# A change to a kernel

A Trainium2 kernel in raw Bass. Each change is traced through the code before it is run; then its result is given, and at the end why.

## The inputs

From the reference program:

~~~python
kernel_name = 'mk_xattn_seq_d4_seqx_r8_43d06f'
~~~

The reference program's inputs, by name, type and shape:

~~~text
x: float32 [32, 64, 256]
ctx_2048: float32 [32, 64, 256]
mask_Bx1xSxS2_ff0: float32 [32, 1, 64, 64]
mask_1x1xSxS2_fc1: float32 [1, 1, 64, 64]
mask_Bx1xSxS2_ff1: float32 [32, 1, 64, 64]
L0_xattn_ln1_scale: float32 [256]
L0_xattn_ln1_offset: float32 [256]
L0_xattn_wq1: float32 [256, 2048]
L0_xattn_bq1: float32 [2048]
L0_xattn_wk1: float32 [256, 2048]
L0_xattn_bk1: float32 [2048]
L0_xattn_wv1: float32 [256, 2048]
L0_xattn_bv1: float32 [2048]
L0_xattn_wo1: float32 [2048, 256]
L0_xattn_bo1: float32 [256]
L0_xattn_bias_k1: float32 [1, 1, 16, 128]
L0_xattn_bias_v1: float32 [1, 1, 16, 128]
L0_xattn_ln2_scale: float32 [256]
L0_xattn_ln2_offset: float32 [256]
L0_xattn_wq2: float32 [256, 2048]
L0_xattn_bq2: float32 [2048]
L0_xattn_wk2: float32 [256, 2048]
L0_xattn_bk2: float32 [2048]
L0_xattn_wv2: float32 [256, 2048]
L0_xattn_bv2: float32 [2048]
L0_xattn_wo2: float32 [2048, 256]
L0_xattn_bo2: float32 [256]
L0_xattn_bias_k2: float32 [1, 1, 16, 128]
L0_xattn_bias_v2: float32 [1, 1, 16, 128]
L0_xattn_ln_mlp_scale: float32 [256]
L0_xattn_ln_mlp_offset: float32 [256]
L0_xattn_w_fc1: float32 [256, 1024]
L0_xattn_b_fc1: float32 [1024]
L0_xattn_w_fc2: float32 [1024, 256]
L0_xattn_b_fc2: float32 [256]
L1_xattn_Wq: float32 [256, 256]
L1_xattn_bq: float32 [256]
L1_xattn_Wk: float32 [256, 64]
L1_xattn_bk: float32 [64]
L1_xattn_Wv: float32 [256, 64]
L1_xattn_bv: float32 [64]
L1_xattn_Wo: float32 [256, 256]
L1_xattn_bo: float32 [256]
L1_xattn_gamma: float32 [256]
L1_xattn_beta: float32 [256]
L2_xattn_Wn: float32 [64, 64]
L2_xattn_bn: float32 [64]
L2_xattn_Wm: float32 [64, 64]
L2_xattn_bm: float32 [64]
L2_xattn_Wl: float32 [64, 64]
L2_xattn_bl: float32 [64]
L2_xattn_Wo: float32 [64, 64]
L2_xattn_bo: float32 [64]
L3_xattn_ln1_s: float32 [256]
L3_xattn_ln1_b: float32 [256]
L3_xattn_w_qkv: float32 [256, 768]
L3_xattn_b_qkv: float32 [768]
L3_xattn_w_ao: float32 [256, 256]
L3_xattn_b_ao: float32 [256]
L3_xattn_ln2_s: float32 [256]
L3_xattn_ln2_b: float32 [256]
L3_xattn_w_q: float32 [256, 256]
L3_xattn_b_q: float32 [256]
L3_xattn_w_kv: float32 [256, 512]
L3_xattn_b_kv: float32 [512]
L3_xattn_w_co: float32 [256, 256]
L3_xattn_b_co: float32 [256]
L3_xattn_ln3_s: float32 [256]
L3_xattn_ln3_b: float32 [256]
L3_xattn_w1: float32 [256, 1024]
L3_xattn_b1: float32 [1024]
L3_xattn_w2: float32 [1024, 256]
L3_xattn_b2: float32 [256]
~~~

## The kernel

This version passes the check below. Parts that the changes do not touch are left out, as marked.

~~~python
from contextlib import ExitStack
import numpy as np
import concourse.bass as bass
from concourse import mybir
F32 = mybir.dt.float32
F32R = mybir.dt.float32r
ALU = mybir.AluOpType
ACT = mybir.ActivationFunctionType
AX = mybir.AxisListType.X
P = 128
BATCH, SEQ, D = 32, 64, 256
TOK = BATCH * SEQ
NT = TOK // P
GT = 4
NG = NT // GT
GN = GT * P
CH = D // P
HB = P // SEQ
CROSSED_CONTEXT = True
class Chip:
# ... lines 21 to 25 left out
        self.one = self.sb("one", [P, 1])
        self.ctx_moments = self.sb("ctx_moments", [P, NT, 2])
        self.x_stats = self.sb("x_stats", [P, NT, 6])
        self.x_moments = self.sb("x_moments", [P, NT, 2])
        self.ctx_inverse = self.sb("ctx_inverse", [P, NT])
        self.minus_half = self.sb("minus_half", [P, 1])
        self.ctx_hi = self.sb("ctx_hi", [P, CH, TOK], F32R)
        self.ctx_lo = self.sb("ctx_lo", [P, CH, TOK], F32R)
        self.h_hi = self.sb("h_hi", [P, CH, TOK], F32R)
        self.h_lo = self.sb("h_lo", [P, CH, TOK], F32R)
    def sb(self, name, shape, dtype=F32, stack=None):
        return (stack or self.stack).enter_context(self.nc.sbuf_tensor(name, shape, dtype))
    def ps(self, name, shape, stack):
        return stack.enter_context(self.nc.psum_tensor(name, shape, F32))
    def sem(self, name):
        self.stage_sems.append(self.nc.alloc_semaphore(name=name))
        return self.stage_sems[-1]
# ... lines 43 to 48 left out
def measure(chip, dve, t):
    return dve.bn_stats(tile_of(chip.x_stats, t), tile_of(chip.x, t))
# ... lines 51 to 67 left out
def columns(vector):
    return vector.rearrange("(c p) -> p c", p=P)
def load(chip):
    nc, I = chip.nc, chip.inputs
    with ExitStack() as stack:
        rows = chip.sb("ctx_rows", [P, NT, D], F32, stack)
        turned = [chip.ps(f"ctx_turned{g}", [P, CH, GN], stack) for g in range(NG)]
        whole = [chip.sb(f"ctx_whole{i}", [P, CH, GN], F32, stack) for i in range(2)]
        whole_done = chip.sem("ctx_whole_done")
# ... lines 77 to 85 left out
            def _(sp):
                for g in range(NG):
                    sp.dma_start(rows[:, g * GT:(g + 1) * GT, :],
                                 ctx_rows[:, g * GT:(g + 1) * GT, :]).then_inc(rows_in[g], 16)
                for g in range(NG):
                    sp.dma_start(chip.x[:, g * GT:(g + 1) * GT, :], x_rows[:, g * GT:(g + 1) * GT, :]).then_inc(x_in[g], 16)
            @block.gpsimd
            def _(pool):
                pool.memset(chip.one[:], 1.0)
                pool.memset(chip.minus_half[:], -0.5)
                pool.memset(chip.ident[:], 0.0).then_inc(ident_set, 1)
                pool.wait_ge(ident_set, 1)
                pool.affine_select(out=chip.ident[:], in_=chip.ident[:], compare_op=ALU.not_equal, fill=1.0,
                                   base=0, pattern=[[-1, P]], channel_multiplier=1).then_inc(ident_set, 1)
                for g in range(NG):
                    for c in range(CH):
                        pool.wait_ge(whole_done, CH * g + c + 1)
                        pool.tensor_tensor(chip.ctx_lo[:, c, g * GN:(g + 1) * GN], whole[g % 2][:, c, :],
                                           chip.ctx_hi[:, c, g * GN:(g + 1) * GN].bitcast(F32), ALU.subtract).then_inc(lo_done, 1)
            @block.tensor
            def _(pe):
                pe.wait_ge(ident_set, 2)
                for g in range(NG):
                    pe.wait_ge(rows_in[g], 16)
                    for c in range(CH):
                        crossed = turned[g][:, c, :].rearrange("p (m b a k) -> p m a b k", b=HB, a=2, k=SEQ)
                        for j in range(GT):
                            last = pe.transpose(crossed[:, j // 2, j % 2, :, :],
                                                rows[:, g * GT + j, c * P:(c + 1) * P], chip.ident[:])
                        last.then_inc(ctx_turned, 1)
            @block.scalar
            def _(act):
                for g in range(NG):
                    for c in range(CH):
                        act.wait_ge(ctx_turned, CH * g + c + 1)
                        act.activation(chip.ctx_hi[:, c, g * GN:(g + 1) * GN], turned[g][:, c, :],
                                       ACT.Copy).then_inc(hi_done, 1)
                        if g >= 2:
                            act.wait_ge(lo_done, (g - 2) * CH + c + 1)
                        act.activation(whole[g % 2][:, c, :], turned[g][:, c, :], ACT.Copy).then_inc(whole_done, 1)
# ... lines 126 to 138 left out
def turn_input(chip, tag, scale=None, offset=None, beside=None, bare=False):
    nc = chip.nc
    scaled_norm = scale is not None
    norm = scaled_norm or bare
    beside = beside or {}
    with ExitStack() as stack:
        def sb(name, shape, dtype=F32):
            return chip.sb(f"{tag}_{name}", shape, dtype, stack)
        def sem(name):
            return chip.sem(f"{tag}_{name}")
        spread, inverse = sb("spread", [P, NT]), sb("inverse", [P, NT])
        rows = sb("rows", [P, NT, D]) if norm else chip.x
        TB = 3
        whole = [sb(f"whole{b}", [P, CH, GN]) for b in range(2)]
        gain = sb("gain", [P, 2, CH])
        turned = [chip.ps(f"{tag}_turned{b}", [P, CH, GN], stack) for b in range(TB)]
        gain_in, gathered, spread_done, inverse_done, rows_done, turned_done, hi_done, whole_done, lo_done = (
            sem(s) for s in ("gain_in", "gathered", "spread_done", "inverse_done", "rows_done", "turned_done",
                             "hi_done", "whole_done", "lo_done"))
        with nc.Block() as block:
            @block.sync
            def _(sp):
                if scaled_norm:
                    sp.dma_start(gain[:, 0, :], columns(scale), allow_slow_non_contiguous=True).then_inc(gain_in, 16)
                    sp.dma_start(gain[:, 1, :], columns(offset), allow_slow_non_contiguous=True).then_inc(gain_in, 16)
                if "sync" in beside:
                    beside["sync"](sp)
                if scaled_norm:
                    sp.wait_ge(gain_in, 32)
            @block.gpsimd
            def _(pool):
                if norm:
                    invert_spread(chip, pool, 1e-5, spread, inverse, gathered, spread_done, inverse_done)
                if "gpsimd" in beside:
                    beside["gpsimd"](pool)
# ... lines 174 to 207 left out
            def _(dve):
# ... lines 209 to 213 left out
                if norm:
                    gather_moments(chip, dve, gathered)
                    for t in range(NT):
                        if t % GT == 0:
                            dve.wait_ge(inverse_done, t // GT + 1)
                        dve.tensor_scalar(rows[:, t, :], chip.x[:, t, :], chip.x_moments[:, t, 0:1], inverse[:, t:t + 1],
                                          ALU.subtract, ALU.mult).then_inc(rows_done, 1)
                for g in range(NG):
# ... lines 222 to 235 stand in the diff
    SCALE = 1.0 / float(np.sqrt(np.float32(K)))
    I = chip.inputs
    wt = {k: I[f"L0_xattn_{k}{n}"] for k in ("wq", "wk", "wv", "wo", "bq", "bk", "bv", "bo", "bias_k", "bias_v")}
# ... lines 239 to 242 left out
    HP = 2
    ITEMS = HP * NG
    PASSES = H // HP
    with ExitStack() as keep:
# ... lines 247 to 267 left out
            def sb(name, shape, dtype=F32):
                return chip.sb(f"{tag}_{name}", shape, dtype, stack)
# ... lines 270 to 294 left out
            def tensor(pe):
                pe.wait_ge(rows_in, 80)
                for i in range(5):
                    last = pe.transpose(cols_ps[:, i, :], bias_rows[:, i, :], chip.ident[0:H, 0:H])
                last.then_inc(cols_turned, 1)
# ... lines 300 to 312 left out
        with ExitStack() as stack:
            def sb(name, shape, dtype=F32):
                return chip.sb(f"{tag}_{name}", shape, dtype, stack)
            def split(name, shape):
                return sb(name + "_hi", shape, F32R), sb(name + "_lo", shape, F32R)
# ... lines 318 to 360 left out
            with nc.Block() as block:
# ... lines 362 to 552 left out
                def _(dve):
# ... lines 554 to 556 left out
                    def slots(i, j, this, mid, prev):
# ... lines 558 to 608 left out
                        if prev and p == HP - 1:
                            rows, _ = tiles(j - 2)
# ... lines 611 to 613 left out
                            dve.tensor_tensor(chip.x[:, rows, :], o_ps[:], chip.x[:, rows, :], ALU.add).then_inc(added, 1)
                            if not mid:
                                dve.wait_ge(added, PASSES * NG)
# ... lines 617 to 623 stand in the diff
    with ExitStack() as stack:
        def sb(name, shape, dtype=F32):
            return chip.sb(f"{tag}_{name}", shape, dtype, stack)
        def sem(name):
            return chip.sem(f"{tag}_{name}")
        if prepared:
            w1_hi, w1_lo, w2_hi, w2_lo, b1_cols, b2_row = prepared
        else:
            raw1, raw2 = sb("raw1", [P, CH, FC * P]), sb("raw2", [P, FC, D])
            w1_hi, w1_lo = sb("w1_hi", [P, CH, FC * P], F32R), sb("w1_lo", [P, CH, FC * P], F32R)
            w2_hi, w2_lo = sb("w2_hi", [P, FC, D], F32R), sb("w2_lo", [P, FC, D], F32R)
            b1_rows, b1_cols, b2_row = sb("b1_rows", [FC, P]), sb("b1_cols", [P, FC]), sb("b2_row", [P, D])
        b1_in, b2_in, w1_in, w2_in, b1_turned, b1_ready, w_hi_done, w_lo_done = (
            sem(s) for s in ("b1_in", "b2_in", "w1_in", "w2_in", "b1_turned", "b1_ready", "w_hi_done", "w_lo_done"))
        def prepare(before):
# ... lines 639 to 648 left out
            def tensor(pe):
                pe.wait_ge(b1_in, 16)
                pe.transpose(b1_ps[:], b1_rows[:], chip.ident[0:FC, 0:FC]).then_inc(b1_turned, 1)
            def vector(dve):
                dve.wait_ge(w_hi_done, 1)
                dve.tensor_tensor(w1_lo[:], raw1[:], w1_hi[:].bitcast(F32), ALU.subtract).then_inc(w_lo_done, 1)
                dve.wait_ge(b1_turned, 1)
                dve.tensor_copy(b1_cols[:], b1_ps[:]).then_inc(b1_ready, 1)
            turn_input(chip, f"{tag}h", scale, offset, dict(sync=sync, gpsimd=gpsimd, tensor=tensor, vector=vector))
        if not prepared:
            with ExitStack() as before:
                prepare(before)
        hidden = [sb(f"hidden{b}", [P, GN]) for b in range(2)]
# ... lines 662 to 667 stand in the diff
            sem(s) for s in ("b2_added", "hidden_made", "hidden_done", "hi_done", "lo_done", "used", "out_free"))
        with nc.Block() as block:
            @block.gpsimd
            def _(pool):
                if not prepared:
# ... lines 673 to 678 stand in the diff
                    tokens = slice(g * GN, (g + 1) * GN) if isinstance(g, int) else bass.ds(g * GN, GN)
                    if not (isinstance(g, int) and g == 0 and f < 2):
                        pe.wait_ge(hidden_done, g * FC + f - 1)
                    for c in range(CH):
                        last = product(pe, hidden_ps[f % 2][:], w1_hi[:, c, f * P:(f + 1) * P],
# ... lines 684 to 690 stand in the diff
                        elif more:
                            first(g + 1, f + LEAD - FC)
                        if f == 0:
                            if not prepared:
                                pe.wait_ge(w_lo_done, 2)
                            pe.wait_ge(out_free, g + 1)
                        pe.wait_ge(hi_done, g * FC + f + 1)
                        pe.wait_ge(lo_done, g * FC + f + 1)
                        for t in range(GT):
# ... lines 700 to 711 stand in the diff
                    again = not (isinstance(g, int) and g == 0 and f < 2)
                    act.wait_ge(hidden_made, g * FC + f + 1)
                    if again:
                        act.wait_ge(lo_done, g * FC + f - 1)
                    act.activation(hidden[f % 2][:], hidden_ps[f % 2][:], function,
                                   bias=b1_cols[:, f:f + 1]).then_inc(hidden_done, 1)
                    act.wait_ge(hidden_done, g * FC + f + 1)
# ... lines 719 to 730 left out
            def _(dve):
                def low(g, f):
                    dve.wait_ge(hi_done, g * FC + f + 1)
                    dve.tensor_tensor(hidden_lo[f % 2][:], hidden[f % 2][:], hidden_hi[f % 2][:].bitcast(F32),
                                      ALU.subtract).then_inc(lo_done, 1)
# ... lines 736 to 742 stand in the diff
                        low(g, f)
                def output(g):
                    dve.wait_ge(used, g * FC + FC)
                    rows = chip.x[:, g * GT:(g + 1) * GT, :] if isinstance(g, int) else chip.x[:, bass.ds(g * GT, GT), :]
                    dve.tensor_tensor(rows, out_ps[:, :, 0:D], rows, ALU.add).then_inc(out_free, 1)
                    dve.wait_ge(out_free, g + 2)
                dve.memset(idle[:], 0.0).then_inc(out_free, 1)
# ... lines 750 to 758 left out
                with dve.Fori(0, NG - 2) as g:
                    output(g)
                    lows(g + 1, g)
# ... lines 762 to 831 stand in the diff
    QB = D // P
    QS = 2 * QB
    PER = HALF // HD
    VC = kv_heads * HD
    KB = max(1, VC // P)
    CHUNK = 16
    CT = heads // CHUNK
    PH = len(phases)
    TILES = PH * NT
    CHUNKS = TILES * CT
    HW = HD + 1
    LAG = 3
# ... lines 844 to 848 left out
    NGS = PH * NG
    GS = GT * CT
# ... lines 851 to 856 left out
    def sem(name):
        return chip.sem(f"{tag}_{name}")
# ... lines 859 to 881 left out
    def normed_pair(s):
        t = added_tile(s - 1) if s > 0 else None
        return t // 2 if t is not None and t % 2 == 1 and (t < TILES - NT or following) else None
# ... lines 885 to 890 left out
    with ExitStack() as keep:
        def sb(name, shape, dtype=F32):
            return chip.sb(f"{tag}_{name}", shape, dtype, keep)
        def split(name, shape):
            return sb(name + "_hi", shape, F32R), sb(name + "_lo", shape, F32R)
# ... lines 896 to 903 stand in the diff
            ph["mask_bias"] = sb(f"mask_bias{i}", [P, ph["mask_tiles"], SEQ]) if multiply else None
        with ExitStack() as stack:
# ... lines 906 to 910 left out
            prepared = [phase_weights(chip, f"{tag}{i}", ph, stack, heads, kv_heads, score_scale, multiply, by_set, ordered)
                        for i, ph in enumerate(phases)]
# ... lines 913 to 918 stand in the diff
                pool.memset(side_mask[:], 1.0).then_inc(masks_made, 1)
                pool.wait_ge(masks_made, 1)
# ... lines 921 to 935 left out
            def tensor(pe):
                for p in prepared:
                    p["tensor"](pe)
# ... lines 939 to 948 left out
        kb = [sb(f"kb{b}", [P, KB, GT * HB, PER, SEQ]) for b in range(2)]
        score = [sb(f"score{b}", [P, CHUNK, SEQ]) for b in range(LAG)]
        top = [sb(f"top{b}", [P, CHUNK]) for b in range(LAG)]
        weight_t = sb("weight_t", [P, CHUNK // 2, P])
        inverse = sb("inverse", [P, heads])
# ... lines 954 to 960 stand in the diff
        out_ps = chip.ps(f"{tag}_out_ps", [P, 2, D], stack)
        banks = (bank_a, bank_b)
        q_made, k_made, q_taken, k_taken, parts_act, parts_dve, value_made, value_taken, bo_added = (
            sem(s) for s in ("q_made", "k_made", "q_taken", "k_taken", "parts_act", "parts_dve", "value_made", "value_taken", "bo_added"))
        scores_made, masked, biased, top_done, shifted, exp_done = (
            sem(s) for s in ("scores_made", "masked", "biased", "top_done", "shifted", "exp_done"))
        turned = [sem(f"turned{i}") for i in range(2)]
# ... lines 968 to 979 stand in the diff
            return len(FIRST_ACT) + g * PARTS
        def made_before(what, s):
            return (QB if what == "q" else KB) + sum(1 for i in range(s) if (j := job_of(i)) and j[0] == what)
# ... lines 983 to 987 left out
        def pair_columns(h, m):
            return h[:, :, m % (NT // 2) * 2 * P:(m % (NT // 2) + 1) * 2 * P]
        with nc.Block() as block:
            @block.sync
            def _(sp):
                if "sync" in extra:
                    extra["sync"](sp)
            @block.gpsimd
            def _(pool):
# ... lines 997 to 1001 left out
                def shift(s):
                    pool.wait_ge(top_done, s + 1)
                    pool.tensor_tensor(score[s % LAG][:], score[s % LAG][:], top[s % LAG][:].rearrange("p (h a) -> p h a", a=1)
                                       .to_broadcast([P, CHUNK, SEQ]), ALU.subtract).then_inc(shifted, 1)
                def bias(s):
                    ph, t = phases[s // CT // NT], s // CT % NT
                    mb = ph["mask_bias"][:, 0:1, :] if ph["mask_tiles"] == 1 else ph["mask_bias"][:, t:t + 1, :]
                    pool.wait_ge(masked, s + 1)
                    pool.tensor_tensor(score[s % LAG][:], score[s % LAG][:], mb.to_broadcast([P, CHUNK, SEQ]),
                                       ALU.add).then_inc(biased, 1)
                def spread_of_pair(m):
# ... lines 1013 to 1021 stand in the diff
                    if tile_start(s) is not None:
                        add_bias(tile_start(s))
                    if s < CHUNKS:
# ... lines 1025 to 1033 left out
            def _(pe):
# ... lines 1035 to 1053 left out
                def scores(s):
                    T = s // CT
# ... lines 1056 to 1089 left out
                def attend(c):
                    T = c // CT
# ... lines 1092 to 1115 left out
                def output(T):
                    wo = phases[T // NT]["w"]["o"]
                    pe.wait_ge(o_lo_done, T + 1)
                    for c in range(CH):
                        last = product(pe, out_ps[:, 1, :], o_t[0][:, c, :], o_t[1][:, c, :], wo[0][:, c, :], wo[1][:, c, :],
                                       start=c == 0, stop=c == CH - 1)
                    last.then_inc(out_made, 1)
# ... lines 1123 to 1137 left out
                for s in range(SLOTS):
# ... lines 1139 to 1155 left out
                    if job is not None:
                        if c >= 0:
                            pe.wait_ge(turned_taken[1], c + 1)
                        else:
                            pe.wait_ge(q_taken, made_before("q", s))
                            pe.wait_ge(k_taken, made_before("k", s))
                        project(bank_b, *job)
                    if 0 <= c < CHUNKS:
# ... lines 1164 to 1171 stand in the diff
                    bias_cols = phases[g // NG]["bias_cols"]
                    act.wait_ge(k_made, g * KB + x + 1)
                    act.activation(kc[:, x, :], src[:], ACT.Identity, bias=bias_cols[:, BK + x:BK + x + 1]).then_inc(k_taken, 1)
                def spread(m, g):
                    act.wait_ge(k_taken, g * KB + m // PER + 1)
                    out, in_, own = part(m, g, kc)
                    act.activation(out, in_, ACT.Copy, scale=own).then_inc(parts_act, 1)
# ... lines 1179 to 1185 left out
                def take_values(m):
                    act.wait_ge(value_made, m + 1)
                    at = 2 * m % VR * HB
                    for a in range(2):
                        src = bank_a[a * SEQ:(a + 1) * SEQ, 0:2 * VC].rearrange("p (n h j f) -> p j n h f", n=2, j=2, f=HD)
                        own = slice(at + a * HB, at + a * HB + 2) if phases[2 * m // NT]["crossed"] else slice(at + a, at + a + HB + 1, HB)
                        for j in range(2):
# ... lines 1193 to 1201 stand in the diff
                for x in range(KB):
                    take_keys(banks[x], x, 0)
                    for m in FIRST_ACT:
                        if m // PER == x:
# ... lines 1206 to 1211 stand in the diff
                    if done is not None:
                        take_rows(done)
                    if normed_pair(s) is not None:
                        take_normed(normed_pair(s))
                    parts, g = spread_of(s)
# ... lines 1217 to 1229 left out
            def _(dve):
# ... lines 1231 to 1265 left out
                def add_output(T):
                    t = T % NT
                    dve.wait_ge(bo_added, T + 1)
                    dve.wait_ge(out_made, T + 1)
                    dve.tensor_tensor(chip.x[:, t, :], out_ps[:, 1, :], chip.x[:, t, :], ALU.add).then_inc(out_added, 1)
                    dve.wait_ge(out_added, T + 1)
                    measure(chip, dve, t).then_inc(ln_measured, 1)
                def gather(m):
                    dve.wait_ge(ln_measured, 2 * m + 2)
# ... lines 1275 to 1292 stand in the diff
                        take_queries(banks[n % 2], x, 0)
                for m in FIRST_DVE:
                    dve.wait_ge(k_taken, m // PER + 1)
                    out, in_, own = part(m, 0, kc)
                    dve.tensor_scalar(out, in_, own, None, ALU.mult).then_inc(parts_dve, 1)
                for s in range(SLOTS):
                    done, job, added = ended_tile(s), job_of(s), added_tile(s)
                    if done is not None:
                        normalise(done)
                    if added is not None:
# ... lines 1303 to 1310 stand in the diff
                        rest_of_rows(done)
                    if not multiply and s < CHUNKS:
                        find_top(s)
# ... lines 1314 to 1321 left out
def phase_weights(chip, tag, ph, stack, heads, kv_heads, score_scale, multiply, by_set, ordered):
    HD = D // heads
    GROUPS = heads // kv_heads
    HALF = 64
    QB = D // P
    VC = kv_heads * HD
    KB = max(1, VC // P)
# ... lines 1329 to 1331 left out
    normed = ph["normed"] if ph["norm"] is not None else ""
    def sem(name):
        return chip.sem(f"{tag}_{name}")
# ... lines 1335 to 1343 left out
    gain = sbp("gain", [P, 2, CH])
# ... lines 1345 to 1347 left out
        sem(s) for s in ("raw_in", "mask_in", "bias_in", "bias_spread", "bias_turned", "bias_ready",
                         "mask_ready", "ordered_done", "w_hi_done", "w_lo_done"))
# ... lines 1350 to 1444 left out
    return dict(sync=sync, tensor=tensor, scalar=scalar, vector=vector)
# ... lines 1446 to 1448 left out
        def sb(name, shape):
            return chip.sb(f"{tag}_{name}", shape, F32, stack)
        spread, inverse, away = sb("spread", [P, NT]), sb("inverse", [P, NT]), sb("away", [P, NT])
        gain, shift = sb("gain", [P, D]), sb("shift", [P, D])
        rows = sb("rows", [P, NT, D])
        gain_in, shift_in, gathered, spread_done, inverse_done, away_done, rows_done, scaled, done = (
            chip.sem(f"{tag}_{s}") for s in ("gain_in", "shift_in", "gathered", "spread_done", "inverse_done", "away_done",
                                             "rows_done", "scaled", "done"))
# ... lines 1457 to 1461 left out
            def _(sp):
                sp.dma_start(gain[:], gamma.rearrange("(a n) -> a n", a=1).to_broadcast([P, D])).then_inc(gain_in, 16)
                sp.dma_start(shift[:], beta.rearrange("(a n) -> a n", a=1).to_broadcast([P, D])).then_inc(shift_in, 16)
                beside["sync"](sp)
            @block.gpsimd
            def _(pool):
                beside["gpsimd"](pool)
                invert_spread(chip, pool, 1e-6, spread, inverse, gathered, spread_done, inverse_done)
                pool.wait_ge(gain_in, 16)
                for g in range(NG):
                    pool.wait_ge(rows_done, g * GT + GT)
                    part = rows[:, g * GT:(g + 1) * GT, :]
                    pool.tensor_tensor(part, part, same_for_all(gain), ALU.mult).then_inc(scaled, 1)
            @block.scalar
            def _(act):
                for g in range(NG):
                    act.wait_ge(away_done, g + 1)
                    for j in range(GT):
                        t = g * GT + j
                        act.activation(rows[:, t, :], chip.x[:, t, :], ACT.Identity, bias=away[:, t:t + 1],
                                       scale=inverse[:, t:t + 1]).then_inc(rows_done, 1)
# ... lines 1483 to 1507 left out
def layer0_mlp(chip):
    I = chip.inputs
# ... lines 1510 to 1512 left out
def layer1(chip):
    I = {k[9:]: v for k, v in chip.inputs.items() if k.startswith("L1_xattn_")}
    phase = dict(q=(I["Wq"], I["bq"]), k=(I["Wk"], I["bk"]), v=(I["Wv"], I["bv"]), o=(I["Wo"], I["bo"]), norm=None,
                 source=(chip.ctx_hi, chip.ctx_lo), crossed=True, mask=chip.inputs["mask_Bx1xSxS2_ff0"])
# ... lines 1517 to 1523 stand in the diff
    (q, k, v), (k2, v2) = parts(I["w_qkv"], I["b_qkv"], 3), parts(I["w_kv"], I["b_kv"], 2)
    phases = [dict(q=q, k=k, v=v, o=(I["w_ao"], I["b_ao"]), norm=(I["ln1_s"], I["ln1_b"]), normed="qkv",
                   source=(chip.h_hi, chip.h_lo), crossed=False, mask=chip.inputs["mask_1x1xSxS2_fc1"]),
              dict(q=(I["w_q"], I["b_q"]), k=k2, v=v2, o=(I["w_co"], I["b_co"]), norm=(I["ln2_s"], I["ln2_b"]), normed="q",
# ... lines 1528 to 1538 stand in the diff
    NB = HB * CH
    tag = "l2"
    with ExitStack() as stack:
        def sb(name, shape):
            return chip.sb(f"{tag}_{name}", shape, F32, stack)
        def sem(name):
            return chip.sem(f"{tag}_{name}")
        context = sb("context", [P, NT, D])
        w_rows, w_cols = sb("w_rows", [P, 4, P]), sb("w_cols", [P, 4, P])
        bias = sb("bias", [P, 4])
# ... lines 1549 to 1565 left out
        normed = [sb(f"normed{b}", [P, 2, D]) for b in range(2)]
# ... lines 1567 to 1577 left out
        mo_ps, out_ps = chip.ps(f"{tag}_mo_ps", [P, 512], stack), chip.ps(f"{tag}_out_ps", [P, 512], stack)
        normed_done, conv_made, value_made, maps_done, value_done, score_made, top_done, exp_done, inv_done, weight_a, weight_b = (
            sem(s) for s in ("normed_done", "conv_made", "value_made", "maps_done", "value_done", "score_made",
                             "top_done", "exp_done", "inv_done", "weight_a", "weight_b"))
        turned_taken = [sem(f"turned_taken{b}") for b in range(HB)]
        turned, mo_made, mo_done, out_made, out_done = (
            sem(s) for s in ("turned", "mo_made", "mo_done", "out_made", "out_done"))
# ... lines 1585 to 1747 left out
def build(nc, inputs, out):
    with ExitStack() as stack:
        chip = Chip(nc, inputs, stack)
        load(chip)
# ... lines 1752 to 1759 stand in the diff
    from concourse.bass_utils import run_bass_kernel_spmd as _run
    nc = _bacc.Bacc("TRN2", target_bir_lowering=False, num_devices=1)
    arrays, aps = {}, {}
# ... lines 1763 to 1770 left out
~~~

## The check

Each version is built for the chip and then run in the instruction-level simulator with its race detector on. The run must end, and the outputs must be finite and agree with the reference within bounds. A version can fail by a data race, a semaphore race, a deadlock, NaN or inf, wrong values, a read of memory that it has not written, or a refusal by the build. The simulator fills memory that was never written with NaN and refuses most reads of bytes that still belong to an earlier tile.

## Change 1, to the kernel above

~~~diff
--- before.py
+++ after.py
@@ -222,14 +222,6 @@
                     if g == NG - 1 and "vector" in beside:
                         beside["vector"](dve)
                     rest(g)
-def store(chip, out):
-    rows = out.rearrange("b s d -> (b s) d").rearrange("(t p) d -> p t d", p=P)
-    stored = chip.sem("stored")
-    with chip.nc.Block() as block:
-        @block.sync
-        def _(sp):
-            sp.dma_start(rows, chip.x[:]).then_inc(stored, 16)
-            sp.wait_ge(stored, 16)
 def wide_attention(chip, tag, n):
     nc = chip.nc
     H, K = 16, 128
@@ -617,7 +609,7 @@
                                 for t in range(NT - GT, NT):
                                     measure(chip, dve, t)
                     passes(dve, slots)
-def dense_mlp(chip, tag, scale, offset, w1, b1, w2, b2, function, prepared=None):
+def dense_mlp(chip, tag, scale, offset, w1, b1, w2, b2, function, prepared=None, out=None):
     nc = chip.nc
     FC = w1.shape[1] // P
     LEAD = 2
@@ -662,6 +654,7 @@
         hidden_hi = [sb(f"hidden_hi{b}", [P, GN], F32R) for b in range(2)]
         hidden_lo = [sb(f"hidden_lo{b}", [P, GN], F32R) for b in range(2)]
         idle = sb("idle", [P, 1])
+        tile_made, tile_added, stored = sem("tile_made"), sem("tile_added"), sem("stored")
         hidden_ps = [chip.ps(f"{tag}_hidden_ps{b}", [P, GN], stack) for b in range(2)]
         out_ps = chip.ps(f"{tag}_out_ps", [P, GT, 512], stack)
         b2_added, hidden_made, hidden_done, hi_done, lo_done, used, out_free = (
@@ -673,6 +666,17 @@
                     pool.wait_ge(b2_in, 16)
                 pool.tensor_tensor(chip.x[:], chip.x[:], b2_row[:].rearrange("p (a n) -> p a n", a=1)
                                    .to_broadcast([P, NT, D]), ALU.add).then_inc(b2_added, 1)
+            @block.sync
+            def _(sp):
+                if out is not None:
+                    for g in range(NG - 1):
+                        own = slice(g * GT, (g + 1) * GT)
+                        sp.wait_ge(out_free, g + 2)
+                        sp.dma_start(out[:, own, :], chip.x[:, own, :]).then_inc(stored, 16)
+                    for j in range(GT):
+                        sp.wait_ge(tile_added, j + 1)
+                        sp.dma_start(out[:, NT - GT + j, :], chip.x[:, NT - GT + j, :]).then_inc(stored, 16)
+                    sp.wait_ge(stored, 16 * (NG - 1 + GT))
             @block.tensor
             def _(pe):
                 def first(g, f):
@@ -684,7 +688,7 @@
                                        w1_lo[:, c, f * P:(f + 1) * P], chip.h_hi[:, c, tokens],
                                        chip.h_lo[:, c, tokens], start=c == 0, stop=c == CH - 1)
                     last.then_inc(hidden_made, 1)
-                def group(g, more):
+                def group(g, more, by_tile=False):
                     for f in range(FC):
                         if f + LEAD < FC:
                             first(g, f + LEAD)
@@ -700,12 +704,14 @@
                             tok = slice(t * P, (t + 1) * P)
                             last = product(pe, out_ps[:, t, 0:D], hidden_hi[f % 2][:, tok], hidden_lo[f % 2][:, tok],
                                            w2_hi[:, f, :], w2_lo[:, f, :], start=f == 0, stop=f == FC - 1)
+                            if by_tile and f == FC - 1 and t < GT - 1:
+                                last.then_inc(tile_made, 1)
                         last.then_inc(used, 1)
                 for f in range(LEAD):
                     first(0, f)
                 with pe.Fori(0, NG - 1) as g:
                     group(g, True)
-                group(NG - 1, False)
+                group(NG - 1, False, out is not None)
             @block.scalar
             def _(act):
                 def chunk(g, f):
@@ -736,7 +742,7 @@
                 def lows(g, done=None):
                     for f in range(LEAD, FC):
                         low(g, f)
-                        if done is not None and f - LEAD < GT:
+                        if done is not None and out is None and f - LEAD < GT:
                             measure(chip, dve, done * GT + f - LEAD)
                 def lead(g):
                     for f in range(LEAD):
@@ -762,70 +768,95 @@
                     lead(g + 2)
                 output(NG - 2)
                 lows(NG - 1, NG - 2)
-                output(NG - 1)
-                for t in range(NT - GT, NT):
-                    measure(chip, dve, t)
-def mlp_weights(chip, tag, w1, b1, w2, b2, norm, keep, LAST):
+                if out is not None:
+                    for j in range(GT):
+                        if j < GT - 1:
+                            dve.wait_ge(tile_made, j + 1)
+                        else:
+                            dve.wait_ge(used, NG * FC)
+                        own = chip.x[:, NT - GT + j, :]
+                        dve.tensor_tensor(own, out_ps[:, j, 0:D], own, ALU.add).then_inc(tile_added, 1)
+                else:
+                    output(NG - 1)
+                    for t in range(NT - GT, NT):
+                        measure(chip, dve, t)
+def mlp_weights(chip, tag, w1, b1, w2, b2, norm, keep):
     FC = w1.shape[1] // P
-    def views(flat):
-        half = CH * FC * P
-        return (flat[:, 0:half].rearrange("p (c n) -> p c n", c=CH), flat[:, half:2 * half].rearrange("p (f n) -> p f n", f=FC))
-    (w1_hi, w2_hi), (w1_lo, w2_lo) = (views(t[:].rearrange("p c n -> p (c n)")) for t in (chip.ctx_hi, chip.ctx_lo))
+    PIECE = 512
+    HALVES = FC * P // PIECE
+    FIRST = 10
+    AFTER = (0, 0, 1, 1)
     def sb(name, shape):
         return chip.sb(f"{tag}_{name}", shape, F32, keep)
-    b1_row, b1_cols, b2_row, gain = sb("b1_row", [1, FC * P]), sb("b1_cols", [P, FC]), sb("b2_row", [P, D]), sb("gain", [P, 2, CH])
+    b1_cols, b2_row, gain = sb("b1_cols", [P, FC]), sb("b2_row", [P, D]), sb("gain", [P, 2, CH])
+    raw1 = sb("raw1", [P, PIECE])
+    found_in = chip.sem(f"{tag}_small_in")
+    def head_sync(sp):
+        for i in range(2):
+            sp.dma_start(gain[:, i, :], columns(norm[i]), allow_slow_non_contiguous=True).then_inc(found_in, 16)
+        sp.dma_start(b1_cols[:], b1.rearrange("(f p) -> p f", p=P), allow_slow_non_contiguous=True).then_inc(found_in, 16)
+        sp.dma_start(b2_row[:], b2.rearrange("(a n) -> a n", a=1).to_broadcast([P, D])).then_inc(found_in, 16)
+        sp.wait_ge(found_in, 64)
+    def parts(found):
+        w1_hi, w1_lo = (found["place"][:, i, :].rearrange("p (c n) -> p c n", c=CH) for i in range(2))
+        w2_hi, w2_lo = (t[:].rearrange("p c n -> p (c n)")[:, 0:FC * D].rearrange("p (f n) -> p f n", f=FC)
+                        for t in (chip.ctx_hi, chip.ctx_lo))
+        return w1_hi, w1_lo, w2_hi, w2_lo
     def beside(found):
-        small_in, w1_in, w2_in, w1_hi_done, w2_hi_done, w2_lo_done, b1_made, b1_ready = (
-            chip.sem(f"{tag}_{x}") for x in ("small_in", "w1_in", "w2_in", "w1_hi_done", "w2_hi_done", "w2_lo_done", "b1_made", "b1_ready"))
-        bank = found["bank"]
-        raw1, raw2 = views(found["spare"])
+        w1_in, w2_in, w1_hi_done, w1_lo_done, w2_hi_done, w2_lo_done = (
+            chip.sem(f"{tag}_{x}") for x in ("w1_in", "w2_in", "w1_hi_done", "w1_lo_done", "w2_hi_done", "w2_lo_done"))
+        w1_hi, w1_lo, w2_hi, w2_lo = parts(found)
+        raw2 = found["spare"].rearrange("p (f n) -> p f n", n=D)[:, 0:FC, :]
+        pieces = [(c, slice(h * PIECE, (h + 1) * PIECE)) for c in range(CH) for h in range(HALVES)]
+        quarter = FC // len(AFTER)
+        def piece_of(k):
+            i = (k + FIRST) // 2
+            return i if (k + FIRST) % 2 == 0 and 0 <= i < len(pieces) else None
         def sync(sp):
-            for i in range(2):
-                sp.dma_start(gain[:, i, :], columns(norm[i]), allow_slow_non_contiguous=True).then_inc(small_in, 16)
-            sp.dma_start(b1_row[:], b1.rearrange("(a n) -> a n", a=1)).then_inc(small_in, 16)
-            sp.dma_start(b2_row[:], b2.rearrange("(a n) -> a n", a=1).to_broadcast([P, D])).then_inc(small_in, 16)
-            for free, count in found["free"]:
+            for i, (c, cols) in enumerate(pieces):
+                if i > 0:
+                    sp.wait_ge(w1_lo_done, i)
+                sp.dma_start(raw1[:], w1[c * P:(c + 1) * P, cols]).then_inc(w1_in, 16)
+            for free, count in found["spare_free"]:
                 sp.wait_ge(free, count)
-            sp.dma_start(raw1, w1.rearrange("(c p) n -> p c n", p=P)).then_inc(w1_in, 16)
             sp.dma_start(raw2, w2.rearrange("(f p) n -> p f n", p=P)).then_inc(w2_in, 16)
-            sp.wait_ge(small_in, 64)
         def scalar(act, k):
-            if k == 0:
-                act.wait_ge(w1_in, 16)
-                act.wait_ge(small_in, 64)
-                for c in range(CH):
-                    last = act.activation(w1_hi[:, c, :], raw1[:, c, :], ACT.Copy, scale=gain[:, 0, c:c + 1])
-                last.then_inc(w1_hi_done, 1)
-            if k == 1:
-                act.wait_ge(w2_in, 16)
-                act.activation(w2_hi, raw2, ACT.Copy).then_inc(w2_hi_done, 1)
+            i = piece_of(k)
+            if i is not None:
+                c, cols = pieces[i]
+                if i == 0:
+                    for free, count in found["place_free"]:
+                        act.wait_ge(free, count)
+                act.wait_ge(w1_in, 16 * (i + 1))
+                act.activation(w1_hi[:, c, cols], raw1[:], ACT.Copy).then_inc(w1_hi_done, 1)
+            for n, after in enumerate(AFTER):
+                if k == after:
+                    if n == 0:
+                        act.wait_ge(w2_in, 16)
+                        for free, count in found["context_free"]:
+                            act.wait_ge(free, count)
+                    own = slice(n * quarter, (n + 1) * quarter)
+                    act.activation(w2_hi[:, own, :], raw2[:, own, :], ACT.Copy).then_inc(w2_hi_done, 1)
         def gpsimd(pool, k):
-            if k == 2:
-                pool.wait_ge(w2_hi_done, 1)
-                pool.tensor_tensor(w2_lo, raw2, w2_hi.bitcast(F32), ALU.subtract).then_inc(w2_lo_done, 1)
-        def tensor(pe, k):
-            if k == LAST:
-                pe.wait_ge(*found["bank_free"])
-                pe.wait_ge(w1_in, 16)
-                pe.wait_ge(small_in, 64)
-                for f in range(FC):
-                    own = slice(f * P, (f + 1) * P)
-                    pe.matmul(bank[:, f:f + 1], b1_row[0:1, own], chip.one[0:1, 0:1], start=True, stop=False)
-                    for c in range(CH):
-                        last = pe.matmul(bank[:, f:f + 1], raw1[:, c, own], gain[:, 1, c:c + 1], start=False, stop=c == CH - 1)
-                last.then_inc(b1_made, 1)
+            for n, after in enumerate(AFTER):
+                if k == after + 1:
+                    own = slice(n * quarter, (n + 1) * quarter)
+                    pool.wait_ge(w2_hi_done, n + 1)
+                    pool.tensor_tensor(w2_lo[:, own, :], raw2[:, own, :], w2_hi[:, own, :].bitcast(F32),
+                                       ALU.subtract).then_inc(w2_lo_done, 1)
         def vector(dve, k):
-            if k == LAST:
-                dve.wait_ge(b1_made, 1)
-                dve.tensor_copy(b1_cols[:], bank[:, 0:FC]).then_inc(b1_ready, 1)
-                dve.wait_ge(w1_hi_done, 1)
-                for c in range(CH):
-                    dve.scalar_tensor_tensor(w1_lo[:, c, :], raw1[:, c, :], gain[:, 0, c:c + 1], w1_hi[:, c, :].bitcast(F32),
-                                             ALU.mult, ALU.subtract)
-        return dict(sync=sync, scalar=scalar, gpsimd=gpsimd, tensor=tensor, vector=vector)
-    return beside, (w1_hi, w1_lo, w2_hi, w2_lo, b1_cols, b2_row)
-def narrow_attention(chip, tag, heads, kv_heads, phases, score_scale, multiply, before, beside=None, following=False):
+            i = piece_of(k)
+            if i is not None:
+                c, cols = pieces[i]
+                dve.wait_ge(w1_hi_done, i + 1)
+                dve.tensor_tensor(w1_lo[:, c, cols], raw1[:], w1_hi[:, c, cols].bitcast(F32), ALU.subtract).then_inc(w1_lo_done, 1)
+        return dict(sync=sync, scalar=scalar, gpsimd=gpsimd, vector=vector)
+    def finished(found):
+        return (*parts(found), b1_cols, b2_row)
+    return dict(head_sync=head_sync, beside=beside, finished=finished, gain=gain)
+def narrow_attention(chip, tag, heads, kv_heads, phases, score_scale, multiply, before, beside=None, place=None):
     nc = chip.nc
+    following = beside is not None
     HD = D // heads
     GROUPS = heads // kv_heads
     HALF = 64
@@ -896,8 +927,12 @@
         head_mask = sb("head_mask", [P, PER])
         vb = sb("vb", [P, VR * HB, kv_heads, HW])
         for i, ph in enumerate(phases):
-            ph["w"] = {"q": split(f"wq{i}", [P, CH, D]), "k": split(f"wk{i}", [P, CH, KB * P]),
-                       "v": split(f"wv{i}", [P, CH, VC]), "o": split(f"wo{i}", [P, CH, D])}
+            if i == 0 and place is not None:
+                four = place[:].rearrange("p i (k c n) -> p i k c n", k=4, c=CH)
+                ph["w"] = {k: (four[:, 0, x, :, :], four[:, 1, x, :, :]) for x, k in enumerate("qkvo")}
+            else:
+                ph["w"] = {"q": split(f"wq{i}", [P, CH, D]), "k": split(f"wk{i}", [P, CH, KB * P]),
+                           "v": split(f"wv{i}", [P, CH, VC]), "o": split(f"wo{i}", [P, CH, D])}
             ph["bias_cols"], ph["bo_row"] = sb(f"bias_cols{i}", [P, NV]), sb(f"bo_row{i}", [P, D])
             ph["mask_tiles"] = 1 if multiply and ph["mask"].shape[0] == 1 else NT
             ph["masks"] = sb(f"masks{i}", [P, ph["mask_tiles"], SEQ])
@@ -913,6 +948,8 @@
             def sync(sp):
                 for p in prepared:
                     p["sync"](sp)
+                if beside:
+                    beside["head_sync"](sp)
             def gpsimd(pool):
                 pool.memset(head_pick[:], 1.0)
                 pool.memset(vb[:], 0.0)
@@ -954,7 +991,7 @@
         rows = sb("rows", [P, D])
         o_t = split("o_t", [P, CH, P])
         normed = sb("normed", [P, 2, D])
-        ln_spread, ln_inverse = sb("ln_spread", [P, NT]), sb("ln_inverse", [P, NT])
+        ln_spread, ln_inverse, ln_away = sb("ln_spread", [P, NT]), sb("ln_inverse", [P, NT]), sb("ln_away", [P, NT])
         score_ps = [chip.ps(f"{tag}_score_ps{b}", [P, CHUNK, SEQ], stack) for b in range(2)]
         bank_a, bank_b = chip.ps(f"{tag}_turn_value_ps", [P, 512], stack), chip.ps(f"{tag}_turn_proj_ps", [P, 512], stack)
         attn_ps = chip.ps(f"{tag}_attn_ps", [P, 512], stack)
@@ -968,12 +1005,14 @@
         turned_taken = [sem(f"turned_taken{i}") for i in range(2)]
         attn_made, inverse_done, rows_done, rows_turned, o_hi_done, o_lo_done, out_made, out_added = (
             sem(s) for s in ("attn_made", "inverse_done", "rows_done", "rows_turned", "o_hi_done", "o_lo_done", "out_made", "out_added"))
-        ln_measured, ln_gathered, ln_spread_done, ln_inverse_done, normed_done, normed_turned, h_hi_done, h_lo_done = (
-            sem(s) for s in ("ln_measured", "ln_gathered", "ln_spread_done", "ln_inverse_done", "normed_done", "normed_turned",
+        whole_done = sem("whole_done")
+        ln_measured, ln_gathered, ln_spread_done, ln_inverse_done, ln_away_done, normed_done, normed_turned, h_hi_done, h_lo_done = (
+            sem(s) for s in ("ln_measured", "ln_gathered", "ln_spread_done", "ln_inverse_done", "ln_away_done", "normed_done", "normed_turned",
                              "h_hi_done", "h_lo_done"))
-        extra = beside(dict(bank=bank_b, bank_free=(turned_taken[1], CHUNKS), spare=kb[NGS % 2][:].rearrange("p k u h f -> p (k u h f)"),
-                            free=((value_made, TILES // 2), (k_made, NGS * KB), (q_made, NGS * QB), (scores_made, CHUNKS - GS)))) \
-            if beside else {}
+        found = dict(place=place, place_free=((out_made, NT),), spare=kb[NGS % 2][:].rearrange("p k u h f -> p (k u h f)"),
+                     spare_free=((scores_made, CHUNKS - GS),), context_free=((value_made, TILES // 2), (k_made, NGS * KB)))
+        extra = beside["beside"](found) if beside else {}
+        whole = sb("whole", [P, CH, 2 * P]) if beside else None
         FIRST_ACT = [m for m in range(PARTS) if m % 2 == 0]
         FIRST_DVE = [m for m in range(PARTS) if m % 2 == 1]
         def parts_by_act(g):
@@ -1013,9 +1052,13 @@
                     two = slice(m % (NT // 2) * 2, m % (NT // 2) * 2 + 2)
                     pool.wait_ge(ln_gathered, m + 1)
                     pool.tensor_scalar(ln_spread[:, two], chip.x_moments[:, two, 1], 1e-5, None, ALU.add).then_inc(ln_spread_done, 1)
-                    pool.wait_ge(ln_spread_done, m + 1)
+                    pool.wait_ge(ln_spread_done, 2 * m + 1)
                     pool.tensor_tensor(ln_inverse[:, two], ln_spread[:, two], chip.minus_half[:].to_broadcast([P, 2]),
                                        ALU.pow).then_inc(ln_inverse_done, 1)
+                    pool.wait_ge(ln_inverse_done, m + 1)
+                    pool.tensor_tensor(ln_spread[:, two], chip.x_moments[:, two, 0], ln_inverse[:, two], ALU.mult).then_inc(ln_spread_done, 1)
+                    pool.wait_ge(ln_spread_done, 2 * m + 2)
+                    pool.tensor_scalar(ln_away[:, two], ln_spread[:, two], -1.0, None, ALU.mult).then_inc(ln_away_done, 1)
                 for s in range(SLOTS):
                     if multiply and 0 <= s - 1 < CHUNKS:
                         shift(s - 1)
@@ -1164,8 +1207,6 @@
                         attend(c)
                     if done is not None:
                         output(done)
-                    if "tensor" in extra:
-                        extra["tensor"](pe, s - CHUNKS)
             @block.scalar
             def _(act):
                 def take_keys(src, x, g):
@@ -1193,9 +1234,26 @@
                             to = vb[j * SEQ:(j + 1) * SEQ, own, :, 0:HD].rearrange("p n (h j) f -> p j n h f", j=2)
                             last = act.activation(to[:, j, :, :, :], src[:, j, :, :, :], ACT.Copy)
                     last.then_inc(value_taken, 1)
+                def norm(m):
+                    act.wait_ge(ln_away_done, m + 1)
+                    if m > 0:
+                        act.wait_ge(normed_turned, m)
+                    for a in range(2):
+                        t = (2 * m + a) % NT
+                        last = act.activation(normed[:, a, :], chip.x[:, t, :], ACT.Identity, bias=ln_away[:, t:t + 1],
+                                              scale=ln_inverse[:, t:t + 1])
+                    last.then_inc(normed_done, 1)
                 def take_normed(m):
                     act.wait_ge(normed_turned, m + 1)
-                    act.activation(pair_columns(chip.h_hi, m), bank_a[:].rearrange("p (c n) -> p c n", c=CH), ACT.Copy).then_inc(h_hi_done, 1)
+                    hi, turned_ = pair_columns(chip.h_hi, m), bank_a[:].rearrange("p (c n) -> p c n", c=CH)
+                    if 2 * m < TILES - NT:
+                        act.activation(hi, turned_, ACT.Copy).then_inc(h_hi_done, 1)
+                    else:
+                        gain = beside["gain"]
+                        for x in range(CH):
+                            last = act.activation(hi[:, x, :], turned_[:, x, :], ACT.Identity, bias=gain[:, 1, x:x + 1],
+                                                  scale=gain[:, 0, x:x + 1])
+                        last.then_inc(h_hi_done, 1)
                 def exponent(c):
                     act.wait_ge(shifted, c + 1)
                     act.activation(score[c % LAG][:], score[c % LAG][:], ACT.Exp).then_inc(exp_done, 1)
@@ -1206,6 +1264,8 @@
                             spread(m, 0)
                 for s in range(SLOTS):
                     c, done, job = s - LAG, ended_tile(s), job_of(s)
+                    if normed_pair(s) is not None:
+                        norm(normed_pair(s))
                     if 0 <= c < CHUNKS:
                         take_weights(c, 0)
                         take_weights(c, 1)
@@ -1275,18 +1335,18 @@
                     for T in (2 * m, 2 * m + 1):
                         last = dve.bn_aggr(chip.x_moments[:, T % NT, :], chip.x_stats[:, T % NT, :])
                     last.then_inc(ln_gathered, 1)
-                def norm(m):
-                    dve.wait_ge(ln_inverse_done, m + 1)
-                    if m > 0:
-                        dve.wait_ge(normed_turned, m)
-                    for a in range(2):
-                        t = (2 * m + a) % NT
-                        last = dve.tensor_scalar(normed[:, a, :], chip.x[:, t, :], chip.x_moments[:, t, 0:1], ln_inverse[:, t:t + 1],
-                                                 ALU.subtract, ALU.mult)
-                    last.then_inc(normed_done, 1)
                 def rest_of_normed(m):
+                    turned_ = bank_a[:].rearrange("p (c n) -> p c n", c=CH)
                     dve.wait_ge(h_hi_done, m + 1)
-                    dve.tensor_tensor(pair_columns(chip.h_lo, m), bank_a[:].rearrange("p (c n) -> p c n", c=CH),
+                    if 2 * m >= TILES - NT:
+                        gain = beside["gain"]
+                        for x in range(CH):
+                            last = dve.tensor_scalar(whole[:, x, :], turned_[:, x, :], gain[:, 0, x:x + 1], gain[:, 1, x:x + 1],
+                                                     ALU.mult, ALU.add)
+                        last.then_inc(whole_done, 1)
+                        dve.wait_ge(whole_done, m + 1 - (TILES - NT) // 2)
+                        turned_ = whole[:]
+                    dve.tensor_tensor(pair_columns(chip.h_lo, m), turned_,
                                       pair_columns(chip.h_hi, m).bitcast(F32), ALU.subtract).then_inc(h_lo_done, 1)
                 for n, (what, x) in enumerate([("k", x) for x in range(KB)] + [("q", x) for x in range(QB)]):
                     if what == "q":
@@ -1303,8 +1363,6 @@
                         add_output(added)
                     if multiply and 0 <= s - 1 < CHUNKS:
                         find_top(s - 1)
-                    if normed_pair(s) is not None:
-                        norm(normed_pair(s))
                     if s < CHUNKS:
                         mask_scores(s)
                     if done is not None:
@@ -1517,7 +1575,7 @@
     narrow_attention(chip, "l1a", 32, 8, [phase], 1.0 / float(np.sqrt(np.float32(8))), False,
                      lambda hooks: turn_input(chip, "l1ah", beside=hooks))
     chip.end_stage()
-def layer3(chip):
+def layer3(chip, out):
     I = {k[9:]: v for k, v in chip.inputs.items() if k.startswith("L3_xattn_")}
     def parts(w, b, n):
         return [(w[:, i * D:(i + 1) * D], b[i * D:(i + 1) * D]) for i in range(n)]
@@ -1528,11 +1586,12 @@
                    source=(chip.ctx_hi, chip.ctx_lo), crossed=True, mask=chip.inputs["mask_Bx1xSxS2_ff1"])]
     mlp = (I["w1"], I["b1"], I["w2"], I["b2"])
     with ExitStack() as keep:
-        beside, prepared = mlp_weights(chip, "l3w", *mlp, (I["ln3_s"], I["ln3_b"]), keep, 3)
+        place = chip.sb("l3w_place", [P, 2, 4 * CH * D], F32R, keep)
+        beside = mlp_weights(chip, "l3w", *mlp, (I["ln3_s"], I["ln3_b"]), keep)
         narrow_attention(chip, "l3a", 16, 16, phases, 1.0 / float(np.sqrt(np.float32(16))), True,
-                         lambda hooks: turn_input(chip, "l3ah", beside=hooks, bare=True), beside, following=True)
+                         lambda hooks: turn_input(chip, "l3ah", beside=hooks, bare=True), beside, place)
         chip.end_stage()
-        dense_mlp(chip, "l3m", None, None, *mlp, ACT.Gelu_apprx_tanh, prepared)
+        dense_mlp(chip, "l3m", None, None, *mlp, ACT.Gelu_apprx_tanh, beside["finished"](dict(place=place)), out)
 def layer2(chip):
     nc = chip.nc
     I = {k[9:]: v for k, v in chip.inputs.items() if k.startswith("L2_xattn_")}
@@ -1752,8 +1811,7 @@
         layer0(chip)
         layer1(chip)
         layer2(chip)
-        layer3(chip)
-        store(chip, out)
+        layer3(chip, out.rearrange("b s d -> (b s) d").rearrange("(t p) d -> p t d", p=P))
 _OUT = (BATCH, SEQ, D)
 def kernel(**inputs):
     import concourse.bacc as _bacc
~~~

### Trace

1. The hunks in order.
- `store` is removed; `dense_mlp` gains `out` and the semaphores `tile_made`, `tile_added`, `stored`.
- New sync block: DMAs of `chip.x` to `out`, by group, then by tile.
- PE `group` gains `by_tile` and increments `tile_made`.
- `lows` drops `measure` when `out` is given.
- DVE tail: per-tile add of `out_ps[:, j, 0:D]` into `chip.x`.
- `mlp_weights` is rewritten: `raw1` [P, 512], w1 into `place`, w2 into `ctx_hi`/`ctx_lo`, `head_sync` with `found_in`, no tensor hook.
- Phase 0 weights are viewed in `place`; `head_sync` is called in the head block.
- `ln_away`, `whole`, `whole_done`, `ln_away_done`, `found` are added.
- Pool `spread_of_pair` increments `ln_spread_done` twice per pair.
- `norm` moves from DVE to ACT; gain is applied in `take_normed` and `rest_of_normed`.
- `layer3` allocates `place` and passes `out`.

2. Constants: NT=16, GT=4, NG=4, CH=2. Layer 3 has heads=16, so CT=1, TILES=CHUNKS=32, GS=4, KB=2, PER=4. The old views split 4096 columns of `ctx_hi` into two halves of CH·FC·P, so FC is at most 8; `place[:, i, :]` has 2048 columns, 1024 per chunk, which fits FC=8. Then HALVES=2, four pieces, quarter=2. `raw2` needs 8·256=2048 of the 2·8·4·64=4096 columns of `kb`.

3. Group stores. `memset(idle)` brings `out_free` to 1 and `output(g)` to g+2, so `sp.wait_ge(out_free, g + 2)` for g=0,1,2 follows each add. Group 3 goes by tile; `stored` ends at 16·(3+4)=112 and only that full count is awaited. PE's `wait_ge(out_free, g + 1)` needs at most 4, which `output(2)` gives. The `b2_added` wait on DVE lies in lines left out; the tail follows it in DVE's queue.

4. Tile tail. Does DVE read a bank that PE still writes? `out_ps` is [P, 4, 512] fp32, one 2 KiB bank per tile. `tile_made` reaches t+1 on the last matmul of tile t at f=7, for t=0,1,2; PE then writes banks of later tiles only. Tile 3 waits `used` ≥ 4·8=32. For t=3 only `used` is attached, so no matmul carries two increments. The Trainium skill, "PSUM — Partial Sum Buffer", states that matmuls complete in program order, so the count on the last one covers the bank.

5. Pool pair m=0: add brings `ln_spread_done` to 1, wait 1; pow brings `ln_inverse_done` to 1, wait 1; mult to 2, wait 2; then `ln_away`. Pair m=15: waits 31, 16, 32. Every overwrite of `ln_spread` follows a completion wait. The value is x·inv − mean·inv, the same norm as before.

6. ACT `norm(m)` reads `chip.x` after `ln_away_done` ≥ m+1, which chains back through `ln_gathered` and `ln_measured` to `add_output`. It writes `normed` after `normed_turned` ≥ m. Can it close a cycle? In slot s ACT now waits before `take_weights`. Tile 2m+1 was added by DVE in slot s−1, and the old DVE `norm` waited in slot s for `ln_inverse_done`, so the Pool step depends on work before that point. The placing of `spread_of_pair` and of the PE transpose of `normed` is in lines left out. Does Pool's `add_bias` overwrite `chip.x` tile t while ACT reads it? Tile t restarts 16 tiles later, and its queries depend on the normed pair; the waits of `add_bias` are not printed.

7. Pairs m=8..15 take the gain branch. DVE reads `bank_a` after `h_hi_done` ≥ m+1, so ACT has left the bank. `whole_done` for m=8 is awaited at 9−8=1, for m=15 at 8. Is `whole` rewritten while the previous subtract reads it? The subtract of m−1 increments `h_lo_done`; PE reuses `bank_a` for pair m only after that consumer, since the subtract was the bank's last reader in the old code, and `h_hi_done` ≥ m+1 follows. `gain` was loaded in the head block with `sp.wait_ge(found_in, 64)` for four DMAs. In layer 1 `beside` is None, TILES=NT, `following` is false, so `normed_pair` returns None and the branch is never built.

8. w1 pieces. `piece_of(k)` gives i=0..3 at k=−10,−8,−6,−4, slots 22, 24, 26, 28 if k=s−CHUNKS as in the removed tensor call. Piece i: DMA after `w1_lo_done` ≥ i, ACT after `w1_in` ≥ 16(i+1), DVE after `w1_hi_done` ≥ i+1. One DMA is in flight at a time, and `w1_lo_done` ≥ i covers both readers of `raw1`. `place_free` is `out_made` ≥ 16, tile 15's output matmul, the last PE reader of phase 0 weights, since PE's phase 0 projections precede it. The call sites of `extra["scalar"]` and `extra["vector"]` for negative k are left out.

9. w2. The DMA waits `scores_made` ≥ 28, as before, for `kb[0]`. SP reaches it after piece 3's issue, which needs `w1_lo_done` ≥ 3 from slot 26; no cycle with ACT at slot 32. ACT writes `ctx_hi` after `value_made` ≥ 16 and `k_made` ≥ 8·2=16, the context's readers. AFTER=(0,0,1,1): ACT quarters 0,1 at k=0 and 2,3 at k=1; Pool at k=1 waits 1, 2 and at k=2 waits 3, 4. Old hooks used k=0,1,2, so these slots exist. Pool's write of `ctx_lo` is ordered through `w2_hi_done`.

10. Values. The gain and offset were folded into w1 and b1; now they sit in h, and w1, b1 are raw. `b1_cols[p, f]` = b1[f·128+p] matches `w1_hi[:, c, f * P:(f + 1) * P]`. hi is rounded to F32R by ACT and lo = whole − hi, so any difference between the two engines' affine results is absorbed, hi+lo = whole.

11. Legality. ACT `Identity` with pointer bias and scale from PSUM matches `turn_input`; `tensor_scalar` has one PSUM input and two fp32 pointer scalars. `place` is F32R and is written only by engine outputs. The `b1_cols` DMA carries `allow_slow_non_contiguous`, 1024 descriptors.

12. Space per partition. `place` is 16 KiB and replaces phase 0's eight 2 KiB weight tiles. Added: `raw1` 2 KiB, `whole` 2 KiB, `ln_away` 64 B; removed: `b1_row` 4 KiB. The attention stage is about level. `dense_mlp` keeps `place` after the attention tiles are freed.

13. Removed waits. Dropping `measure` matters to no later layer, since layer 3 is last. `q_made` leaves the free list; queries read h, not the context.

14. Weighing. No printed line shows a certain fault. The riskiest new access is ACT's write of w1 over the phase 0 weights in `place`, closed by `act.wait_ge(free, count)` on `out_made` ≥ 16. Next come the moved `norm` on ACT, where a cycle or an unordered `chip.x` access is possible through unprinted lines, and the rewrite of `whole`. The forecast is a pass.

Verdict before the run: it passes the check (chance of passing: 66 in 100).

### Result

The version passed the check.

## Why change 1 passed

A near version failed with a data race:

~~~text
PsumBankConflict: PSUM bank conflict (core 0): DVE READ(l3a_turn_value_ps) and the earlier Activation READ(l3a_turn_value_ps) both use PSUM bank 4, partitions 0-31, and nothing orders them: the earlier instruction is Activation instruction #1681 and engine DVE is only synchronized with Activation instructions through #1679.
Prior Instruction I-11840 : ACT Activation out=[dt.float32r@h_hi_set+2048:[[4096, 128], [1, 256]]] in=[dt.float32@l3a_turn_value_ps_set+256:[[512, 128], [1, 256]], dt.float32@l3w_gain_set+3:[[4, 128], [1, 1]], dt.float32@l3w_gain_set+1:[[4, 128], [1, 1]], 0] func=ActivationFunctionType.Identity  update:S[l3a_h_hi_done]++1
[cut]
~~~

From that version to this one:

~~~diff
--- before.py
+++ after.py
@@ -1338,7 +1338,7 @@
                 def rest_of_normed(m):
                     turned_ = bank_a[:].rearrange("p (c n) -> p c n", c=CH)
+                    dve.wait_ge(h_hi_done, m + 1)
                     if 2 * m >= TILES - NT:
                         gain = beside["gain"]
-                        dve.wait_ge(normed_turned, m + 1)
                         for x in range(CH):
                             last = dve.tensor_scalar(whole[:, x, :], turned_[:, x, :], gain[:, 0, x:x + 1], gain[:, 1, x:x + 1],
@@ -1347,5 +1347,4 @@
                         dve.wait_ge(whole_done, m + 1 - (TILES - NT) // 2)
                         turned_ = whole[:]
-                    dve.wait_ge(h_hi_done, m + 1)
                     dve.tensor_tensor(pair_columns(chip.h_lo, m), turned_,
                                       pair_columns(chip.h_hi, m).bitcast(F32), ALU.subtract).then_inc(h_lo_done, 1)
~~~

The fragile place is the new gain branch of `rest_of_normed`, built for pairs m=8..15. There ACT's `take_normed` reads `bank_a` in two `Identity` activations and DVE reads the same bank in two `tensor_scalar` instructions. `bank_a` is [P, 512] fp32, one 2 KiB bank. The deciding rule is stated by the Trainium skill, "PSUM — Partial Sum Buffer": two engines on one bank and quadrant at once collide, read against read and disjoint columns included, with an error status and wrong data for the readers.

The line that keeps it right is `dve.wait_ge(h_hi_done, m + 1)` at the head of `rest_of_normed`. ACT attaches that increment to its last read of the bank in `take_normed`, so both DVE reads start after it.

The near version had `dve.wait_ge(normed_turned, m + 1)` there, which orders DVE only after PE's transposes, and placed the `h_hi_done` wait below, before the subtract, which in this branch reads `whole` and no longer the bank. The message names the earlier instruction: I-11840, `Identity`, reading `l3a_turn_value_ps_set+256` with `l3w_gain_set+3` and `+1`, the x=1 activation that updates `l3a_h_hi_done`. The DVE reader is cut from the message; the two `tensor_scalar` instructions into `whole` are the only DVE reads of the bank that the diff moves behind the `h_hi_done` wait. Before the change, the same wait directly preceded the single read of `bank_a` in `rest_of_normed`.

The trace in hindsight. Step 7 decided it: "DVE reads `bank_a` after `h_hi_done` ≥ m+1". Steps 3, 6, 8 and 9 rested on left-out lines (`b2_added`, `add_bias`, the placing of `spread_of_pair`, the hook call sites); step 7's argument on rewriting `whole` leaned on an unprinted PE wait, and FC=8 in step 2 was inferred from view sizes. The run settles these doubts for the simulator: no cycle through the moved `norm`, no unordered access to `chip.x`, `whole` or `place`, values within bounds. The chip was not run."}

To carry over. When a change adds a read of a PSUM bank by DVE where ACT also reads it, check that something orders the two readers, as here the wait on ACT's last access to that bank, since a wait on the producing PE instruction orders neither reader against the other.
